# A change to a kernel

A Trainium2 kernel in raw Bass. Each change is traced through the code before it is run; then its result is given, and at the end why.

## The inputs

From the reference program:

~~~python
kernel_name = 'mk_decoder_preln_d2_seqx_r8_765c23'
~~~

The reference program's inputs, by name, type and shape:

~~~text
x: float32 [16, 64, 128]
ctx_1024: float32 [16, 64, 128]
fside_BxSx4_0: float32 [16, 64, 4]
L0_attn_Wr: float32 [1024, 128]
L0_attn_br: float32 [1024]
L0_attn_Wk: float32 [1024, 128]
L0_attn_bk: float32 [1024]
L0_attn_Wv: float32 [1024, 128]
L0_attn_bv: float32 [1024]
L0_attn_Wo: float32 [128, 1024]
L0_attn_bo: float32 [128]
L0_attn_time_decay: float32 [1024]
L0_attn_U: float32 [1024]
L0_xattn_Wq: float32 [1024, 128]
L0_xattn_bq: float32 [1024]
L0_xattn_Wk: float32 [1024, 128]
L0_xattn_bk: float32 [1024]
L0_xattn_Wv: float32 [1024, 128]
L0_xattn_bv: float32 [1024]
L0_xattn_Wo: float32 [128, 1024]
L0_xattn_bo: float32 [128]
L0_xattn_Wg: float32 [16, 8]
L0_xattn_bg: float32 [16]
L0_ffn_w_gate: float32 [384, 128]
L0_ffn_w_up: float32 [384, 128]
L0_ffn_w_down: float32 [128, 384]
L1_attn_W_qkv: float32 [128, 384]
L1_attn_b_qkv: float32 [384]
L1_xattn_Wq: float32 [128, 16, 8]
L1_xattn_Wk: float32 [128, 16, 8]
L1_xattn_Wv: float32 [128, 16, 8]
L1_xattn_Wo: float32 [16, 8, 128]
L1_ffn_rhs: float32 [128, 128]
~~~

## The kernel

This version passes the check below. Parts that the changes do not touch are left out, as marked.

~~~python
import math
from contextlib import ExitStack
import numpy as np
import concourse.bass as bass
from concourse import mybir
F32 = mybir.dt.float32
BF16 = mybir.dt.bfloat16
ALU = mybir.AluOpType
ACT = mybir.ActivationFunctionType
AX = mybir.AxisListType
P = 128
B, S, D = 16, 64, 128
TOK = B * S
HALF = TOK // 2
TILES = TOK // P
H = 16
NCH = 8
HID = 3
BLK = 32
LN_EPS = 1e-5
MAGIC = 12582912.0
QMAX16 = 32767.0
TWO_PI_HI = 6.28125
TWO_PI_LO = 2.0 * math.pi - 6.28125
PI_IN = 3.1415925
CONST_COLS = dict(ident=128, mean=128, t_rem=64, scan_mask=512, head_mask=16, half_mask=2, q_delta=16, pick=135, j_mask=8, phase=1,
                  turn=1)
PAR_COLS = dict(br=8, bk=8, bv=8, td=8, u=8, bo=1, xbq=8, xbk=8, xbv=8, xbo=1, bg=2, wg=16, abq=1, abk=1, abv=16,
                box_n=256)
def offsets(cols):
    at, found = 0, {}
    for name, n in cols.items():
        found[name] = (at, at + n)
        at += n
    return found, at
CONST_AT, CONST_N = offsets(CONST_COLS)
PAR_AT, PAR_N = offsets(PAR_COLS)
class Semaphores:
    pass
def build_program(nc, xT, ctxT, boxes, rkvo, par_in, const_in, xw_in, ffn_in, l1_in, out, g_scratch):
    with ExitStack() as ctx:
        def sb(name, shape, dt=F32):
            return ctx.enter_context(nc.sbuf_tensor(name, shape, dt))
        def sem(name):
            return ctx.enter_context(nc.semaphore(name))
        pA, pB, pC, pD = (ctx.enter_context(nc.psum_tensor(n, [P, 1024], F32)) for n in ("pA", "pB", "pC", "pD"))
# ... lines 47 to 62 left out
        def c(name):
            a, b = CONST_AT[name]
            return const[:, a:b]
        def p(name, i=None, n=1):
            a, b = PAR_AT[name]
            return par[:, a:b] if i is None else par[:, bass.ds(a + i, n)]
        ident, mean_w = c("ident"), c("mean")
        def carver(arena):
            at = [0]
            def carve(n):
                at[0] += n
                assert at[0] <= arena.shape[1], at[0]
                return arena[:, at[0] - n:at[0]]
            return carve
        cg = carver(arena_a)
        feat = cg(4096)
        turns = cg(4096)
        g_sb = cg(8192)
        raw_m = g_sb[:, 0:4096]
        box_m = cg(1024)
        cb = carver(arena_b)
        xnp = cb(B * (S + 2)).rearrange("p (b s) -> p b s", b=B)
        x_mix = [xn, xc, sq]
        wbuf = [cb(512) for _ in range(2)]
        z_sb = [cb(HALF) for _ in range(2)]
        er = [cb(HALF) for _ in range(2)]
        eu = [cb(HALF) for _ in range(2)]
        e_sh = [cb(HALF + 1) for _ in range(2)]
        ev_sh = [cb(HALF + 1) for _ in range(2)]
        euv = [cb(HALF) for _ in range(2)]
        sum_e = [cb(HALF) for _ in range(2)]
        sum_ev = [cb(HALF) for _ in range(2)]
        y_sb = [cb(HALF) for _ in range(2)]
        ca = carver(arena_a)
        ctx_b = [ca(P) for _ in range(2)]
        q_x = [ca(NCH * P).rearrange("p (c t) -> p c t", c=NCH) for _ in range(2)]
        k_bd = [ca(NCH * 2 * P).rearrange("p (c s t) -> p c s t", c=NCH, s=2) for _ in range(2)]
        v_bd = [[ca(NCH * 130).rearrange("p (c s d) -> p c s d", c=NCH, s=2) for _ in range(2)] for _ in range(2)]
        s_x = [ca(1024) for _ in range(2)]
        pt_x = [ca(1024).rearrange("p (c t) -> p c t", c=NCH) for _ in range(2)]
        on_x = [ca(1024) for _ in range(2)]
        ot_x = [ca(1024).rearrange("p (c t) -> p c t", c=NCH) for _ in range(2)]
# ... lines 105 to 133 left out
        r8T = sb("r8T", [P, P], BF16)
        r8 = sb("r8", [P, P], BF16)
        r_diag = cq(P)
        r_row = cq(P)
        yo = cq(TOK)
        s = Semaphores()
        s.par_in = sem("par_in")
        s.const_in = sem("const_in")
        s.x_in = sem("x_in")
        s.boxes_in = sem("boxes_in")
        s.xw_in = sem("xw_in")
        s.ffn_in = sem("ffn_in")
        s.l1_in = sem("l1_in")
        s.w_in0 = sem("w_in0")
        s.w_in1 = sem("w_in1")
        s.g_out = sem("g_out")
        s.g_in = sem("g_in")
        s.ctx_in0 = sem("ctx_in0")
        s.ctx_in1 = sem("ctx_in1")
        s.out_out = sem("out_out")
        s.consts_set = sem("consts_set")
        s.par_set = sem("par_set")
        s.bd_zero = sem("bd_zero")
        s.dve_step = sem("dve_step")
        s.box_a = sem("box_a")
        s.box_b = sem("box_b")
        s.box_wh = sem("box_wh")
        s.box_abs = sem("box_abs")
        s.box_ln = sem("box_ln")
        s.box_m = sem("box_m")
        s.box_t = sem("box_t")
# ... lines 165 to 179 left out
        s.k_psum = sem("k_psum")
        s.v_psum = sem("v_psum")
        s.r_psum = sem("r_psum")
        s.z_done = sem("z_done")
        s.e_done = sem("e_done")
        s.eu_done = sem("eu_done")
        s.er_done = sem("er_done")
        s.e_clip = sem("e_clip")
        s.eu_clip = sem("eu_clip")
        s.er_clip = sem("er_clip")
        s.ev_done = sem("ev_done")
        s.euv_done = sem("euv_done")
        s.sume_done = sem("sume_done")
# ... lines 193 to 198 left out
        s.y_done = sem("y_done")
        s.o_acc = sem("o_acc")
# ... lines 201 to 266 left out
        s.t_ss = sem("t_ss")
        s.t_ln = sem("t_ln")
        s.t_rs = sem("t_rs")
        s.t_q3 = sem("t_q3")
        s.t_qT = sem("t_qT")
        s.t_qTs = sem("t_qTs")
        s.t_mm = sem("t_mm")
        s.t_y = sem("t_y")
        s.r_t = sem("r_t")
        s.r_q = sem("r_q")
        s.r_qs = sem("r_qs")
        s.r_dg = sem("r_dg")
        s.r_row_p = sem("r_row_p")
        s.r_row_s = sem("r_row_s")
        w_in = [s.w_in0, s.w_in1]
        ctx_in = [s.ctx_in0, s.ctx_in1]
        ctx1_in = [s.ctx1_in0, s.ctx1_in1]
        def half(t, h):
            return t[:, h * HALF:(h + 1) * HALF]
        def heads(t, n=H):
            return t.rearrange("p (h k) -> p h k", h=n)
        def cols(t, n):
            return t.unsqueeze(2).to_broadcast([t.shape[0], t.shape[1], n])
        def rows(t, n):
            return t.unsqueeze(1).to_broadcast([t.shape[0], n, t.shape[1]])
        def o_place(cc):
            return (pD, 130 * cc) if cc < 3 else (pD, 512 + 130 * (cc - 3)) if cc < 6 else (pB, 512 + 130 * (cc - 6))
        block = ctx.enter_context(nc.Block())
        def run_steps(eng, step, n=TILES):
            step(0, 0, True, False)
            step(1, 1, True, True)
            with eng.Fori(2, n - 1, 2) as t:
                step(t, 0, True, True)
                step(t + 1, 1, True, True)
            step(n, 0, False, True)
        def run_chunks(eng, step):
            for n in range(4):
                step(n, n // 2, n % 2, n // 2 % 2, True, n > 0, n)
            with eng.Fori(2, NCH - 1, 2) as ch:
                for j in range(4):
                    step(2 * ch + j, ch + j // 2, j % 2, j // 2 % 2, True, True, 99)
            step(2 * NCH, NCH, 0, 0, False, True, 99)
        @block.sync
        def _(sp):
            sp.dma_start(raw_m, boxes.partition_broadcast(P)).then_inc(s.boxes_in, 16)
            sp.dma_start(x[:], xT).then_inc(s.x_in, 16)
            sp.dma_start(par[:], par_in).then_inc(s.par_in, 16)
            sp.dma_start(const[:], const_in).then_inc(s.const_in, 16)
            sp.dma_start(wbuf[0], rkvo[0]).then_inc(w_in[0], 16)
            sp.dma_start(wbuf[1], rkvo[1]).then_inc(w_in[1], 16)
            sp.dma_start(xw[:], xw_in).then_inc(s.xw_in, 16)
            sp.dma_start(ffn_w[:], ffn_in).then_inc(s.ffn_in, 16)
            sp.dma_start(l1w[:], l1_in).then_inc(s.l1_in, 16)
            with sp.Fori(2, NCH - 1, 2) as ch:
                for j in range(2):
                    sp.wait_ge(s.o_acc, 2 * (ch + j) - 2)
                    sp.dma_start(wbuf[j], rkvo[bass.ds(ch + j, 1)].rearrange("o p n -> p (o n)")).then_inc(w_in[j], 16)
            sp.wait_ge(s.g_out, 16 * 16)
            sp.dma_start(logg[:], g_scratch.rearrange("(t p) k -> p t k", p=P)).then_inc(s.g_in, 16)
            sp.wait_ge(s.g_log, 2)
            for j in range(2):
                sp.dma_start(ctx_b[j], ctxT[:, j * P:(j + 1) * P]).then_inc(ctx_in[j], 16)
            with sp.Fori(2, TILES - 1, 2) as t:
                for j in range(2):
                    sp.wait_ge(s.vx_psum, 2 * (t + j) - 2)
                    sp.dma_start(ctx_b[j], ctxT[:, bass.ds((t + j) * P, P)]).then_inc(ctx_in[j], 16)
            sp.wait_ge(s.a_vp, TILES)
            for j in range(2):
                sp.dma_start(xb1[j], ctxT[:, j * P:(j + 1) * P]).then_inc(ctx1_in[j], 16)
            with sp.Fori(2, TILES - 1, 2) as t:
                for j in range(2):
                    sp.wait_ge(s.a_vp, TILES + t + j - 1)
                    sp.dma_start(xb1[j], ctxT[:, bass.ds((t + j) * P, P)]).then_inc(ctx1_in[j], 16)
            for h in range(2):
                sp.wait_ge(s.t_y, h + 1)
                sp.dma_start(out.rearrange("(t p) d -> p t d", p=P)[:, 4 * h:4 * h + 4, :],
                             half(yo, h).rearrange("p (t d) -> p t d", d=D)).then_inc(s.out_out, 16)
            sp.wait_ge(s.out_out, 32)
        @block.tensor
        def _(pe):
            def mm(o, l, r, start=True, stop=True, **kw):
                return nc.tensor.matmul(o, l, r, start=start, stop=stop, **kw)
            def layer_norm(n, ready):
                ready()
                for h in range(2):
                    mm(half(pA, h), mean_w, half(x, h)).then_inc(s.ln_mean, 1)
                for h in range(2):
                    pe.wait_ge(s.ln_sq, 2 * n + h + 1)
                    mm(half(pB, h), mean_w, half(sq, h)).then_inc(s.ln_var, 1)
            pe.wait_ge(s.gw_set, 1)
            for cc in range(2):
                for j in range(8):
# ... lines 359 to 362 left out
                    if n >= 4:
                        pe.wait_ge(s.g_clip, n - 3)
                    mm(bank, turns[:, cc * P:(cc + 1) * P], feat[:, j * HALF:(j + 1) * HALF]).then_inc(s.g_psum, 1)
            def ready0():
                pe.wait_ge(s.x_in, 16)
                pe.wait_ge(s.const_in, 16)
            layer_norm(0, ready0)
            pe.wait_ge(s.g_clip, 16)
            for h in range(2):
                mm(half(pD, h), ident, half(x, h), stop=False, skip_group_check=True)
            def rwkv(n, ch, h, u, front, back, n_static):
                if front:
                    if h == 0:
                        pe.wait_ge(w_in[u], 16 * (n_static // 4 + 1) if n_static < 99 else 8 * (ch - u) + 16)
                    if n_static < 2:
                        pe.wait_ge(s.mix_done, 3 * h + 3)
                    else:
                        pe.wait_ge(s.eu_done, n - 1)
                    mm(half(pA, h), wbuf[u][:, 128:256], half(x_mix[1], h)).then_inc(s.k_psum, 1)
                    if n_static >= 2:
                        pe.wait_ge(s.euv_done, n - 1)
                    mm(half(pB, h), wbuf[u][:, 256:384], half(x_mix[2], h)).then_inc(s.v_psum, 1)
                    if n_static >= 2:
                        pe.wait_ge(s.er_done, n - 1)
                    mm(half(pC, h), wbuf[u][:, 0:128], half(x_mix[0], h)).then_inc(s.r_psum, 1)
                if back:
                    pe.wait_ge(s.y_done, n)
                    ub = u if h == 1 else 1 - u
                    mm(half(pD, 1 - h), wbuf[ub][:, 384:512], y_sb[1 - h], start=False, stop=False,
                       skip_group_check=True).then_inc(s.o_acc, 1)
            run_chunks(pe, rwkv)
            layer_norm(1, lambda: pe.wait_ge(s.x1_done, 2))
            pe.wait_ge(s.xw_in, 16)
            wq, wk, wv, wo = (xw[:, 1024 * i:1024 * (i + 1)] for i in range(4))
            for cc in range(NCH):
                last = mm(pD[:, 512:513], wo[:, cc * P:(cc + 1) * P], p("xbv", cc), start=cc == 0, stop=cc == NCH - 1)
            last.then_inc(s.bo2_psum, 1)
            pe.wait_ge(s.bo2_done, 1)
            pe.wait_ge(s.ln_done, 4)
            def xattn(t, u, front, back):
                peeled = isinstance(t, int)
                v = 1 - u
                if back:
                    pe.wait_ge(s.s_done, t)
                    if not peeled or t >= 2:
                        pe.wait_ge(s.ot_done, t - 1)
                    for cc in range(NCH):
                        last = nc.tensor.transpose(pB[:, cc * P:(cc + 1) * P], s_x[v][:, cc * P:(cc + 1) * P], ident)
                    last.then_inc(s.t_psum, 1)
                if front:
# ... lines 413 to 467 left out
            def spread_max(n):
                pe.wait_ge(s.f_amax, n + 1)
                nc.tensor.transpose(pD[0:1, 512:640], small[:, 0:1], ident).then_inc(s.f_tr, 1)
                pe.wait_ge(s.f_gmax, n + 1)
                mm(pD[:, 640:641], ones_row, small[0:1, 1:2]).then_inc(s.f_bc, 1)
            ones_row = c("mean")[0:1, :]
            spread_max(0)
# ... lines 475 to 491 left out
            def attention(base, cross):
                wq1, wk1, wv1 = ((l1w[:, (3 * cross + i) * P:(3 * cross + i + 1) * P]) for i in range(3))
                def step(t, u, front, back):
                    peeled = isinstance(t, int)
                    v = 1 - u
# ... lines 497 to 504 left out
                    if front:
# ... lines 506 to 512 left out
                        mm(pC[:, 512:640], wq1, xn[:, bass.ds(t * P, P)])
                        mm(pC[:, 640:768], wk1, xb1[u]).then_inc(s.a_qk, 1)
                        for b in range(2):
                            for sl in range(2):
# ... lines 517 to 539 left out
                    if back:
# ... lines 541 to 546 left out
                        if cross:
                            nc.tensor.transpose(pD[:, 768:896], on1[v], ident).then_inc(s.a_to, 1)
                            pe.wait_ge(s.a_ot, t)
                            mm(pD[:, 896:1024], l1w[:, 6 * P:7 * P], ot1[v]).then_inc(s.a_wo, 1)
                return step
            pe.wait_ge(s.l1_in, 16)
# ... lines 553 to 557 left out
            run_steps(pe, attention(TILES, 1))
            nc.tensor.transpose(pC[:, 0:P], l1w[:, 7 * P:8 * P], ident).then_inc(s.r_t, 1)
            pe.wait_ge(s.r_q, 1)
            r_t16 = pC[:, 128:192].bitcast(BF16)
            nc.tensor.transpose(r_t16, r8T[:], ident16[:]).then_inc(s.r_qs, 1)
            pe.wait_ge(s.r_dg, 1)
            mm(pC[:, 256:384], mean_w, r_diag).then_inc(s.r_row_p, 1)
            pe.wait_ge(s.a_x, 2 * TILES)
            for h in range(2):
# ... lines 567 to 584 left out
        def _(act):
            def layer_norm(n):
                for h in range(2):
                    act.wait_ge(s.ln_xc, 2 * n + h + 1)
                    nc.scalar.activation(half(sq, h), half(xc, h), ACT.Square).then_inc(s.ln_sq, 1)
                for h in range(2):
                    act.wait_ge(s.ln_var, 2 * n + h + 1)
                    nc.scalar.activation(half(sq, h), half(pB, h), ACT.Ln, bias=eps[:]).then_inc(s.ln_ln, 1)
                    act.wait_ge(s.ln_ln, 2 * n + h + 1)
                    nc.scalar.activation(half(sq, h), half(sq, h), ACT.Exp, scale=-0.5).then_inc(s.ln_rstd, 1)
            TABLES = "natural_log_exp_and_others"
            nc.scalar.preload_act_table_set(TABLES)
            act.wait_ge(s.consts_set, 1)
            act.wait_ge(s.box_abs, 1)
            act.wait_ge(s.box_wh, 1)
# ... lines 600 to 602 left out
            nc.scalar.preload_act_table_set(TABLES)
            for cc in range(2):
                act.wait_ge(s.g_clip, 8 * cc + 8)
                nc.scalar.activation(g_sb[:, 4096 * cc:4096 * (cc + 1)], g_sb[:, 4096 * cc:4096 * (cc + 1)],
                                     ACT.Ln).then_inc(s.g_log, 1)
                act.wait_ge(s.g_log, cc + 1)
                for a in range(8):
                    act.dma_start(g_scratch.rearrange("(b o q) (h m) -> h q (b o) m", o=4, q=16, m=S)[8 * cc + a],
                                  g_sb[16 * a:16 * a + 16, 4096 * cc:4096 * (cc + 1)].rearrange("p (k m) -> p k m", m=S))\
                        .then_inc(s.g_out, 16)
            layer_norm(0)
            act.wait_ge(s.par_set, 3)
            def rwkv(n, ch, h, u, front, back, n_static):
                if front:
                    n1 = n + 1 if isinstance(n, int) else act.to_reg(n + 1)
                    act.wait_ge(s.par_in, 16)
                    act.wait_ge(s.z_done, n1)
                    if n_static >= 2:
                        act.wait_ge(s.sume_done, n - 1)
                    nc.scalar.activation(e_sh[h][:, 1:HALF + 1], z_sb[h], ACT.Exp, bias=p("bk", ch)).then_inc(s.e_done, 1)
                    act.wait_ge(s.par_set, 3)
                    act.wait_ge(s.k_psum, n1)
                    if n_static >= 2:
                        act.wait_ge(s.euv_done, n - 1)
                        act.wait_ge(s.b_done, n - 1)
                    nc.scalar.activation(eu[h], half(pA, h), ACT.Exp, bias=der[:, bass.ds(8 + ch, 1)])\
                        .then_inc(s.eu_done, 1)
                if back:
                    act.wait_ge(s.d_done, n)
                    nc.scalar.activation(er[1 - h], er[1 - h], ACT.Ln).then_inc(s.d_log, 1)
                    act.wait_ge(s.d_log, n)
                    nc.scalar.activation(er[1 - h], er[1 - h], ACT.Exp, scale=-1.0).then_inc(s.d_inv, 1)
                if front:
                    act.wait_ge(s.par_set, 3)
                    act.wait_ge(s.r_psum, n1)
                    if n_static >= 2:
                        act.wait_ge(s.y_done, n - 1)
                    nc.scalar.activation(er[h], half(pC, h), ACT.Exp, bias=der[:, bass.ds(16 + ch, 1)], scale=-1.0)\
                        .then_inc(s.er_done, 1)
            run_chunks(act, rwkv)
            layer_norm(1)
            act.wait_ge(s.bd_zero, 8)
            def xattn(t, u, front, back):
                peeled = isinstance(t, int)
                v = 1 - u
                if back:
                    act.wait_ge(s.t_psum, t)
                    nc.scalar.activation(pt_x[v].rearrange("p c t -> p (c t)"), pB[:, :], ACT.Exp).then_inc(s.pt_done, 1)
                if front:
                    act.wait_ge(s.kx_psum, t + 1)
# ... lines 653 to 669 left out
                if back:
                    act.wait_ge(s.to_psum, t)
                    nc.scalar.activation(ot_x[v].rearrange("p c t -> p (c t)"), pB[:, :], ACT.Copy).then_inc(s.ot_done, 1)
            run_steps(act, xattn)
            layer_norm(2)
# ... lines 675 to 683 left out
            act.wait_ge(s.f_rec, 2)
            nc.scalar.activation(gate, gate, ACT.Identity, scale=small[:, 12:13], bias=small[:, 8:9]).then_inc(s.f_q1, 1)
            act.wait_ge(s.f_q3, 2)
            nc.scalar.activation(sig, gate, ACT.Sigmoid, scale=small[:, 10:11]).then_inc(s.h_sig, 1)
            nc.scalar.preload_act_table_set(TABLES)
            act.wait_ge(s.f_rec, 3)
            nc.scalar.activation(up, up, ACT.Identity, scale=small[:, 22:23], bias=small[:, 8:9]).then_inc(s.f_q1, 1)
            act.wait_ge(s.f_rec, 4)
            nc.scalar.activation(gate, gate, ACT.Identity, scale=small[:, 32:33], bias=small[:, 8:9]).then_inc(s.f_q1, 1)
            act.wait_ge(s.f_rec, 5)
            nc.scalar.activation(gate, gate, ACT.Identity, scale=small[:, 42:43], bias=small[:, 8:9]).then_inc(s.f_q1, 1)
            def attention(base, cross):
                def step(t, u, front, back):
                    v, n = 1 - u, base + t
                    if back:
                        act.wait_ge(s.a_tp, n)
                        nc.scalar.activation(pt1[v].rearrange("p c t -> p (c t)"), pB[:, :], ACT.Exp).then_inc(s.a_pt, 1)
                        if cross:
                            act.wait_ge(s.a_to, n)
                            nc.scalar.activation(ot1[v], pD[:, 768:896], ACT.Copy).then_inc(s.a_ot, 1)
                return step
# ... lines 705 to 708 left out
            for h in range(2):
                act.wait_ge(s.t_x, h + 1)
                nc.scalar.activation(half(xt, h), half(pA, h), ACT.Copy).then_inc(s.t_xs, 1)
            for h in range(2):
                act.wait_ge(s.t_xc, h + 1)
                nc.scalar.activation(half(sqt, h), half(xct, h), ACT.Square).then_inc(s.t_sq, 1)
                act.wait_ge(s.t_ss, h + 1)
                st = small[:, 128 + 8 * h:132 + 8 * h]
                nc.scalar.activation(st, st, ACT.Ln, bias=eps[:], scale=1.0 / D).then_inc(s.t_ln, 1)
                act.wait_ge(s.t_ln, h + 1)
                nc.scalar.activation(st, st, ACT.Exp, scale=-0.5).then_inc(s.t_rs, 1)
            for h in range(2):
                act.wait_ge(s.t_qT, h + 1)
                nc.scalar.activation(half(q8T, h), half(pB, h).bitcast(BF16)[:, 0:HALF], ACT.Copy).then_inc(s.t_qTs, 1)
        @block.gpsimd
        def _(pool):
            g = nc.gpsimd
            g.memset(eps[:], LN_EPS)
            g.memset(small[:, 8:9], MAGIC).then_inc(s.consts_set, 1)
            g.memset(xnp[:, :, 0:1], 0.0)
            g.memset(xnp[:, :, S + 1:S + 2], 0.0)
            for h in range(2):
                g.memset(e_sh[h][:, 0:1], 0.0)
                last = g.memset(ev_sh[h][:, 0:1], 0.0)
            last.then_inc(s.consts_set, 1)
            f4 = feat.rearrange("p (b o m) -> p b o m", b=B, o=4)
            m_wh = box_m[64:128].rearrange("p (b m) -> p b m", b=B).unsqueeze(2).to_broadcast([64, B, 4, S])
            n_wh = small_n[64:128, 0:64].rearrange("p (b o) -> p b o", b=B).unsqueeze(3).to_broadcast([64, B, 4, S])
            pool.wait_ge(s.consts_set, 2)
            pool.wait_ge(s.box_a, 1)
            pool.wait_ge(s.box_b, 1)
            g.tensor_tensor(f4[64:128], m_wh, n_wh, ALU.mult).then_inc(s.box_wh, 1)
            pool.wait_ge(s.box_ln, 1)
            g.tensor_scalar(feat, feat, 100.0, None, ALU.mult).then_inc(s.box_m, 1)
            pool.wait_ge(s.box_m, 1)
            pool.wait_ge(s.const_in, 16)
            g.tensor_scalar(turns, feat, 1.0 / (2 * math.pi), c("turn"), ALU.mult, ALU.add).then_inc(s.box_t, 1)
            pool.wait_ge(s.box_t, 1)
            g.tensor_scalar(turns, turns, MAGIC, MAGIC, ALU.add, ALU.subtract).then_inc(s.box_k, 1)
            def rwkv(n, ch, h, u, front, back, n_static):
                if not front:
                    return
                n1 = n + 1 if isinstance(n, int) else pool.to_reg(n + 1)
                pool.wait_ge(s.consts_set, 2)
                pool.wait_ge(s.eu_done, n1)
                g.tensor_scalar(eu[h], eu[h], math.exp(-20.0), math.exp(10.0), ALU.max, ALU.min).then_inc(s.eu_clip, 1)
                pool.wait_ge(s.eu_clip, n + 1)
                pool.wait_ge(s.sume_done, n + 1)
                g.tensor_tensor(sum_e[h], sum_e[h], eu[h], ALU.add).then_inc(s.b_done, 1)
                pool.wait_ge(s.euv_done, n + 1)
                pool.wait_ge(s.sumev_done, n + 1)
                g.tensor_tensor(sum_ev[h], sum_ev[h], euv[h], ALU.add).then_inc(s.a_done, 1)
                pool.wait_ge(s.consts_set, 2)
                pool.wait_ge(s.er_done, n + 1)
                g.tensor_scalar(er[h], er[h], 2.0 ** 43, None, ALU.min).then_inc(s.er_clip, 1)
            run_chunks(pool, rwkv)
            pool.wait_ge(s.g_out, 16 * 16)
            for u in range(2):
                g.memset(k_bd[u].rearrange("p c s t -> p (c s t)"), 0.0).then_inc(s.ones_set, 1)
                for b in range(2):
                    g.memset(v_bd[u][b].rearrange("p c s d -> p (c s d)"), 0.0).then_inc(s.ones_set, 1)
            pool.wait_ge(s.ones_set, 6)
            for u in range(2):
                for b in range(2):
                    for sl in range(2):
                        g.memset(v_bd[u][b][64 * sl:64 * sl + 64, :, sl, 64:65], 1.0).then_inc(s.bd_zero, 1)
            pool.wait_ge(s.bd_zero, 8)
            pool.wait_ge(s.x3_done, 2)
            for u in range(2):
                for b in range(2):
                    g.memset(v1[u][b].rearrange("p c s d -> p (c s d)"), 0.0).then_inc(s.a_ones, 1)
            pool.wait_ge(s.a_ones, 4)
            for u in range(2):
                for b in range(2):
                    for sl in range(2):
                        g.memset(v1[u][b][64 * sl:64 * sl + 64, :, sl, 8:9], 1.0).then_inc(s.a_ones, 1)
            pool.wait_ge(s.a_ones, 12)
            def attention(base, cross):
                def step(t, u, front, back):
                    if not front:
                        return
                    peeled, n = isinstance(t, int), base + t
                    if not cross:
                        if peeled and t == 0:
                            pool.wait_ge(s.ln_done, 8)
                        if not peeled or t >= 2:
                            pool.wait_ge(s.a_vp, n - 1)
                        g.tensor_copy(xb1[u], xn[:, bass.ds(t * P, P)]).then_inc(s.xb_done, 1)
                    pool.wait_ge(s.a_kb, n + 1)
                    if not peeled or n >= 2:
                        pool.wait_ge(s.a_s, n - 1)
                    g.tensor_tensor(km1[u][:, 11:H, :], rows(kb1[u], 5), cols(c("head_mask")[:, 11:H], P), ALU.mult)\
                        .then_inc(s.a_kp, 1)
# ... lines 802 to 805 left out
        def _(dve):
            v_ = nc.vector
            linked = [0]
            def link(ins):
                linked[0] += 1
                ins.then_inc(s.dve_step, 1)
                dve.wait_ge(s.dve_step, linked[0])
            def layer_norm(n, out_of):
                for h in range(2):
                    dve.wait_ge(s.ln_mean, 2 * n + h + 1)
                    v_.tensor_tensor(half(xc, h), half(x, h), half(pA, h), ALU.subtract).then_inc(s.ln_xc, 1)
                for h in range(2):
                    dve.wait_ge(s.ln_rstd, 2 * n + h + 1)
                    o, split = out_of(h)
                    a, b = half(xc, h), half(sq, h)
                    if split:
                        a, b = (t.rearrange("p (b s) -> p b s", s=S) for t in (a, b))
                    v_.tensor_tensor(o, a, b, ALU.mult).then_inc(s.ln_done, 1)
            dve.wait_ge(s.par_in, 16)
            n4 = p("box_n").rearrange("p (b o k) -> p b o k", b=B, o=4)
            sn = small_n[:, 0:64].rearrange("p (b o) -> p b o", b=B)
# ... lines 827 to 856 left out
            link(v_.scalar_tensor_tensor(feat[0:64], feat[0:64], -1.0, feat[0:64], ALU.mult, ALU.max))
            v_.tensor_scalar(feat[0:64], feat[0:64], 0.001, None, ALU.max).then_inc(s.box_abs, 1)
            v_.tensor_scalar(der[:, 0:8], p("td"), 0.0, -1.0, ALU.max, ALU.mult).then_inc(s.par_set, 1)
            v_.tensor_tensor(der[:, 8:16], p("u"), p("bk"), ALU.add).then_inc(s.par_set, 1)
            v_.tensor_scalar(der[:, 16:24], p("br"), -1.0, None, ALU.mult).then_inc(s.par_set, 1)
            dve.wait_ge(s.const_in, 16)
            v_.tensor_copy(ident16[:], ident).then_inc(s.par_set, 1)
            dve.wait_ge(s.x_in, 16)
            dve.wait_ge(s.consts_set, 2)
            layer_norm_first = lambda h: (xnp[:, 8 * h:8 * h + 8, 1:S + 1], True)
            dve.wait_ge(s.box_k, 1)
            link(v_.scalar_tensor_tensor(feat, turns, -TWO_PI_HI, feat, ALU.mult, ALU.add))
            link(v_.scalar_tensor_tensor(feat, turns, -TWO_PI_LO, feat, ALU.mult, ALU.add))
            link(v_.tensor_scalar(feat, feat, c("phase"), PI_IN, ALU.add, ALU.min))
            v_.tensor_scalar(feat, feat, -PI_IN, None, ALU.max).then_inc(s.box_cl, 1)
            v_.tensor_tensor(turns[:, 0:256].rearrange("p (h q) -> p h q", h=H), cols(p("wg"), 16),
                             rows(c("q_delta"), H), ALU.mult).then_inc(s.gw_set, 1)
# ... lines 874 to 882 left out
            for h in range(2):
# ... lines 884 to 886 left out
                for i in range(3):
                    o = half(x_mix[i], h).rearrange("p (b s) -> p b s", s=S)
                    link(v_.tensor_scalar(o, nxt, 1.0 - weights[i], None, ALU.mult))
                    n += 1
                    v_.scalar_tensor_tensor(o, prev, weights[i], o, ALU.mult, ALU.add).then_inc(s.mix_done, 1)
            dve.wait_ge(s.par_set, 4)
            t_rem = rows(c("t_rem"), 8)
            def rwkv(n, ch, h, u, front, back, n_static):
                if front:
                    dve.wait_ge(s.k_psum, n + 1)
                    if n_static >= 2:
                        dve.wait_ge(s.e_done, n - 1)
                    v_.scalar_tensor_tensor(z_sb[h].rearrange("p (b s) -> p b s", b=8), t_rem, der[:, bass.ds(ch, 1)],
                                            half(pA, h).rearrange("p (b s) -> p b s", b=8), ALU.mult, ALU.add)\
                        .then_inc(s.z_done, 1)
                if back:
                    dve.wait_ge(s.b_done, n)
                    dve.wait_ge(s.er_clip, n)
                    v_.scalar_tensor_tensor(er[1 - h], er[1 - h], 1.0, sum_e[1 - h], ALU.add, ALU.mult)\
                        .then_inc(s.d_done, 1)
                if front:
                    dve.wait_ge(s.e_done, n + 1)
                    e = e_sh[h][:, 1:HALF + 1]
                    v_.tensor_scalar(e, e, math.exp(-20.0), math.exp(10.0), ALU.max, ALU.min).then_inc(s.e_clip, 1)
                    dve.wait_ge(s.v_psum, n + 1)
                    dve.wait_ge(s.e_clip, n + 1)
                    v_.scalar_tensor_tensor(ev_sh[h][:, 1:HALF + 1], half(pB, h), p("bv", ch), e, ALU.add, ALU.mult)\
                        .then_inc(s.ev_done, 1)
                    v_.tensor_tensor_scan(sum_e[h], e_sh[h][:, 0:HALF], c("scan_mask"), 0.0, ALU.add, ALU.mult)\
                        .then_inc(s.sume_done, 1)
                    dve.wait_ge(s.ev_done, n + 1)
                    if n_static >= 2:
                        dve.wait_ge(s.a_done, n - 1)
                    dve.wait_ge(s.eu_clip, n + 1)
                    v_.scalar_tensor_tensor(euv[h], half(pB, h), p("bv", ch), eu[h], ALU.add, ALU.mult)\
                        .then_inc(s.euv_done, 1)
                    v_.tensor_tensor_scan(sum_ev[h], ev_sh[h][:, 0:HALF], c("scan_mask"), 0.0, ALU.add, ALU.mult)\
                        .then_inc(s.sumev_done, 1)
                if back:
                    dve.wait_ge(s.d_inv, n)
                    dve.wait_ge(s.a_done, n)
                    if n_static >= 3:
                        dve.wait_ge(s.o_acc, n - 2)
                    v_.tensor_tensor(y_sb[1 - h], sum_ev[1 - h], er[1 - h], ALU.mult).then_inc(s.y_done, 1)
            run_chunks(dve, rwkv)
            for h in range(2):
                dve.wait_ge(s.o_acc, 2 * NCH)
                v_.tensor_scalar(half(x, h), half(pD, h), p("bo"), None, ALU.add).then_inc(s.x1_done, 1)
            dve.wait_ge(s.x1_done, 2)
            layer_norm(1, lambda h: (half(xn, h), False))
            dve.wait_ge(s.bo2_psum, 1)
            v_.tensor_scalar(der[:, 24:25], pD[:, 512:513], p("xbo"), None, ALU.add).then_inc(s.bo2_done, 1)
            dve.wait_ge(s.bo2_done, 1)
            dve.wait_ge(s.g_in, 16)
            def xattn(t, u, front, back):
                peeled = isinstance(t, int)
                v = 1 - u
# ... lines 944 to 964 left out
                if front:
# ... lines 966 to 972 left out
                    mx = small[:, 80:96]
                    v_.tensor_reduce(mx, heads(s_x[u]), axis=AX.X, op=ALU.max).then_inc(s.s_max, 1)
                    dve.wait_ge(s.s_max, t + 1)
                    v_.tensor_tensor(heads(s_x[u]), heads(s_x[u]), cols(mx, S), ALU.subtract).then_inc(s.s_done, 1)
# ... lines 977 to 993 left out
            def amax(src, n):
                v_.tensor_reduce(small[:, 0:1], src, axis=AX.X, op=ALU.max, apply_absolute_value=True)\
                    .then_inc(s.f_amax, 1)
            def scale_of(n, factor, base):
                dve.wait_ge(s.f_tr, n + 1)
                v_.tensor_reduce(small[0:1, 1:2], pD[0:1, 512:640], axis=AX.X, op=ALU.max).then_inc(s.f_gmax, 1)
                dve.wait_ge(s.f_bc, n + 1)
                if factor is None:
# ... lines 1002 to 1006 left out
                v_.tensor_scalar(small[:, base + 2:base + 3], small[:, base + 1:base + 2],
                                 1.0 if factor is None else factor, None, ALU.mult).then_inc(s.f_rec, 1)
                dve.wait_ge(s.f_rec, n + 1)
            def clip(dst, n):
                link(v_.tensor_scalar(dst, dst, MAGIC, QMAX16, ALU.subtract, ALU.min))
                v_.tensor_scalar(dst, dst, -QMAX16 - 1.0, None, ALU.max).then_inc(s.f_q3, 1)
            dve.wait_ge(s.ln_done, 6)
            amax(xn[:], 0)
# ... lines 1015 to 1046 left out
            for h in range(2):
                dve.wait_ge(s.h_psum, 4 * HID + h + 1)
                v_.tensor_tensor(half(x, h), half(x, h), half(pA, h), ALU.add).then_inc(s.x3_done, 1)
            dve.wait_ge(s.x3_done, 2)
            def attention(base, cross):
                def step(t, u, front, back):
                    peeled, v, n = isinstance(t, int), 1 - u, base + t
                    if front:
# ... lines 1055 to 1058 left out
                        if cross:
                            v_.tensor_scalar(q1[u], pC[:, 512:640], 8.0 ** -0.5, None, ALU.mult).then_inc(s.a_q, 1)
                            v_.tensor_copy(kb1[u], pC[:, 640:768]).then_inc(s.a_kb, 1)
                        else:
                            v_.tensor_scalar(q1[u], pC[:, 512:640], p("abq"), None, ALU.add).then_inc(s.a_q, 1)
                            v_.tensor_scalar(kb1[u], pC[:, 640:768], p("abk"), None, ALU.add).then_inc(s.a_kb, 1)
                        dve.wait_ge(s.a_kb, n + 1)
                        v_.tensor_tensor(km1[u][:, 0:11, :], rows(kb1[u], 11), cols(c("head_mask")[:, 0:11], P),
# ... lines 1067 to 1091 left out
                    if front:
                        dve.wait_ge(s.a_s, n + 1)
                        mx = small[:, 112:128]
                        v_.tensor_reduce(mx, heads(pA[:, :]), axis=AX.X, op=ALU.max).then_inc(s.a_max, 1)
                        dve.wait_ge(s.a_max, n + 1)
                        v_.tensor_tensor(heads(s1[u]), heads(pA[:, :]), cols(mx, S), ALU.subtract).then_inc(s.a_sd, 1)
                    if back:
                        xs = x[:, bass.ds((t - 1) * P, P)]
# ... lines 1100 to 1125 left out
            link(v_.tensor_scalar(rT, rT, MAGIC, 127.0, ALU.subtract, ALU.min))
            v_.tensor_scalar(r8T[:], rT, -127.0, None, ALU.max).then_inc(s.r_q, 1)
            dve.wait_ge(s.r_qs, 1)
            dve.wait_ge(s.r_row_p, 1)
            v_.tensor_copy(r8[:], pC[:, 128:192].bitcast(BF16))
            v_.tensor_copy(r_row, pC[:, 256:384]).then_inc(s.r_row_s, 1)
            def tiles4(t, h):
                return half(t, h).rearrange("p (t d) -> p t d", d=D)
# ... lines 1134 to 1139 left out
            for h in range(2):
# ... lines 1141 to 1151 left out
                link(v_.tensor_scalar(half(xct, h), half(xct, h), MAGIC, MAGIC, ALU.add, ALU.subtract))
                v_.tensor_scalar(half(q8, h), half(xct, h), 127.0, -127.0, ALU.min, ALU.max).then_inc(s.t_q3, 1)
            dve.wait_ge(s.r_row_s, 1)
            for h in range(2):
# ... lines 1156 to 1160 left out
def constants():
    q = np.arange(P)
    found = dict(
        ident=np.eye(P),
        mean=np.full((P, P), 1.0 / D),
        t_rem=np.tile(S - 1.0 - np.arange(S), (P, 1)),
        scan_mask=np.tile(np.arange(HALF) % S != 0, (P, 1)),
# ... lines 1168 to 1176 left out
def kernel(**inputs):
# ... lines 1178 to 1180 left out
    def chunked(v):
        return v.reshape(-1, P).T
# ... lines 1183 to 1185 left out
    rkvo = np.stack([np.concatenate([
        a["L0_attn_Wr"][i:i + P].T, a["L0_attn_Wk"][i:i + P].T, a["L0_attn_Wv"][i:i + P].T,
        a["L0_attn_Wo"][:, i:i + P].T], axis=1) for i in range(0, NCH * P, P)])
    par = dict(
# ... lines 1190 to 1196 left out
        abv=np.tile(a["L1_attn_b_qkv"][2 * P:].reshape(H, 8).T, (16, 1)),
        box_n=np.tile(boxes.reshape(B, 4, 16, 4).transpose(2, 0, 1, 3).reshape(16, 256), (8, 1)),
# ... lines 1199 to 1213 left out
    args = [nc.dram_tensor(k, v.shape, F32, kind="ExternalInput").ap() for k, v in arrays.items()]
    out = nc.dram_tensor("out", (TOK, D), F32, kind="ExternalOutput").ap()
    g_scratch = nc.dram_tensor("g_scratch", (TOK, 1024), F32, kind="Internal").ap()
# ... lines 1217 to 1220 left out
~~~

## The check

Each version is built for the chip and then run in the instruction-level simulator with its race detector on. The run must end, and the outputs must be finite and agree with the reference within bounds. A version can fail by a data race, a semaphore race, a deadlock, NaN or inf, wrong values, a read of memory that it has not written, or a refusal by the build. The simulator fills memory that was never written with NaN and refuses most reads of bytes that still belong to an earlier tile.

## Change 1, to the kernel above

~~~diff
--- before.py
+++ after.py
@@ -83,7 +83,8 @@
         cb = carver(arena_b)
         xnp = cb(B * (S + 2)).rearrange("p (b s) -> p b s", b=B)
         x_mix = [xn, xc, sq]
-        wbuf = [cb(512) for _ in range(2)]
+        w_rkv = [cb(384) for _ in range(2)]
+        w_o = [cb(128) for _ in range(2)]
         z_sb = [cb(HALF) for _ in range(2)]
         er = [cb(HALF) for _ in range(2)]
         eu = [cb(HALF) for _ in range(2)]
@@ -146,6 +147,8 @@
         s.l1_in = sem("l1_in")
         s.w_in0 = sem("w_in0")
         s.w_in1 = sem("w_in1")
+        s.wo_in0 = sem("wo_in0")
+        s.wo_in1 = sem("wo_in1")
         s.g_out = sem("g_out")
         s.g_in = sem("g_in")
         s.ctx_in0 = sem("ctx_in0")
@@ -279,6 +282,7 @@
         s.r_row_p = sem("r_row_p")
         s.r_row_s = sem("r_row_s")
         w_in = [s.w_in0, s.w_in1]
+        wo_in = [s.wo_in0, s.wo_in1]
         ctx_in = [s.ctx_in0, s.ctx_in1]
         ctx1_in = [s.ctx1_in0, s.ctx1_in1]
         def half(t, h):
@@ -312,15 +316,19 @@
             sp.dma_start(x[:], xT).then_inc(s.x_in, 16)
             sp.dma_start(par[:], par_in).then_inc(s.par_in, 16)
             sp.dma_start(const[:], const_in).then_inc(s.const_in, 16)
-            sp.dma_start(wbuf[0], rkvo[0]).then_inc(w_in[0], 16)
-            sp.dma_start(wbuf[1], rkvo[1]).then_inc(w_in[1], 16)
+            for j in range(2):
+                sp.dma_start(w_rkv[j], rkvo[j, :, 0:384]).then_inc(w_in[j], 16)
+                sp.dma_start(w_o[j], rkvo[j, :, 384:512]).then_inc(wo_in[j], 16)
             sp.dma_start(xw[:], xw_in).then_inc(s.xw_in, 16)
             sp.dma_start(ffn_w[:], ffn_in).then_inc(s.ffn_in, 16)
             sp.dma_start(l1w[:], l1_in).then_inc(s.l1_in, 16)
             with sp.Fori(2, NCH - 1, 2) as ch:
                 for j in range(2):
+                    w = rkvo[bass.ds(ch + j, 1)].rearrange("o p n -> p (o n)")
+                    sp.wait_ge(s.r_psum, 2 * (ch + j) - 2)
+                    sp.dma_start(w_rkv[j], w[:, 0:384]).then_inc(w_in[j], 16)
                     sp.wait_ge(s.o_acc, 2 * (ch + j) - 2)
-                    sp.dma_start(wbuf[j], rkvo[bass.ds(ch + j, 1)].rearrange("o p n -> p (o n)")).then_inc(w_in[j], 16)
+                    sp.dma_start(w_o[j], w[:, 384:512]).then_inc(wo_in[j], 16)
             sp.wait_ge(s.g_out, 16 * 16)
             sp.dma_start(logg[:], g_scratch.rearrange("(t p) k -> p t k", p=P)).then_inc(s.g_in, 16)
             sp.wait_ge(s.g_log, 2)
@@ -377,20 +385,24 @@
                     if n_static < 2:
                         pe.wait_ge(s.mix_done, 3 * h + 3)
                     else:
+                        pe.wait_ge(s.z_done, n - 1)
                         pe.wait_ge(s.eu_done, n - 1)
-                    mm(half(pA, h), wbuf[u][:, 128:256], half(x_mix[1], h)).then_inc(s.k_psum, 1)
+                    mm(half(pA, h), w_rkv[u][:, 128:256], half(x_mix[1], h)).then_inc(s.k_psum, 1)
                     if n_static >= 2:
                         pe.wait_ge(s.euv_done, n - 1)
-                    mm(half(pB, h), wbuf[u][:, 256:384], half(x_mix[2], h)).then_inc(s.v_psum, 1)
+                    mm(half(pB, h), w_rkv[u][:, 256:384], half(x_mix[2], h)).then_inc(s.v_psum, 1)
                     if n_static >= 2:
                         pe.wait_ge(s.er_done, n - 1)
-                    mm(half(pC, h), wbuf[u][:, 0:128], half(x_mix[0], h)).then_inc(s.r_psum, 1)
-                if back:
-                    pe.wait_ge(s.y_done, n)
-                    ub = u if h == 1 else 1 - u
-                    mm(half(pD, 1 - h), wbuf[ub][:, 384:512], y_sb[1 - h], start=False, stop=False,
-                       skip_group_check=True).then_inc(s.o_acc, 1)
+                    mm(half(pC, h), w_rkv[u][:, 0:128], half(x_mix[0], h)).then_inc(s.r_psum, 1)
+                if n_static >= 2:
+                    if h == 0:
+                        pe.wait_ge(wo_in[1 - u], 16 * ((n_static - 2) // 4 + 1) if n_static < 99 else 8 * (ch + u))
+                    pe.wait_ge(s.y_done, n - 1)
+                    mm(half(pD, h), w_o[1 - u], y_sb[h], start=False, stop=False, skip_group_check=True)\
+                        .then_inc(s.o_acc, 1)
             run_chunks(pe, rwkv)
+            pe.wait_ge(s.y_done, 2 * NCH)
+            mm(half(pD, 1), w_o[1], y_sb[1], start=False, stop=False, skip_group_check=True).then_inc(s.o_acc, 1)
             layer_norm(1, lambda: pe.wait_ge(s.x1_done, 2))
             pe.wait_ge(s.xw_in, 16)
             wq, wk, wv, wo = (xw[:, 1024 * i:1024 * (i + 1)] for i in range(4))
@@ -615,11 +627,6 @@
             def rwkv(n, ch, h, u, front, back, n_static):
                 if front:
                     n1 = n + 1 if isinstance(n, int) else act.to_reg(n + 1)
-                    act.wait_ge(s.par_in, 16)
-                    act.wait_ge(s.z_done, n1)
-                    if n_static >= 2:
-                        act.wait_ge(s.sume_done, n - 1)
-                    nc.scalar.activation(e_sh[h][:, 1:HALF + 1], z_sb[h], ACT.Exp, bias=p("bk", ch)).then_inc(s.e_done, 1)
                     act.wait_ge(s.par_set, 3)
                     act.wait_ge(s.k_psum, n1)
                     if n_static >= 2:
@@ -627,6 +634,11 @@
                         act.wait_ge(s.b_done, n - 1)
                     nc.scalar.activation(eu[h], half(pA, h), ACT.Exp, bias=der[:, bass.ds(8 + ch, 1)])\
                         .then_inc(s.eu_done, 1)
+                    act.wait_ge(s.par_in, 16)
+                    act.wait_ge(s.z_done, n1)
+                    if n_static >= 2:
+                        act.wait_ge(s.sume_done, n - 1)
+                    nc.scalar.activation(e_sh[h][:, 1:HALF + 1], z_sb[h], ACT.Exp, bias=p("bk", ch)).then_inc(s.e_done, 1)
                 if back:
                     act.wait_ge(s.d_done, n)
                     nc.scalar.activation(er[1 - h], er[1 - h], ACT.Ln).then_inc(s.d_log, 1)
@@ -748,19 +760,12 @@
             def rwkv(n, ch, h, u, front, back, n_static):
                 if not front:
                     return
-                n1 = n + 1 if isinstance(n, int) else pool.to_reg(n + 1)
-                pool.wait_ge(s.consts_set, 2)
-                pool.wait_ge(s.eu_done, n1)
-                g.tensor_scalar(eu[h], eu[h], math.exp(-20.0), math.exp(10.0), ALU.max, ALU.min).then_inc(s.eu_clip, 1)
                 pool.wait_ge(s.eu_clip, n + 1)
                 pool.wait_ge(s.sume_done, n + 1)
                 g.tensor_tensor(sum_e[h], sum_e[h], eu[h], ALU.add).then_inc(s.b_done, 1)
                 pool.wait_ge(s.euv_done, n + 1)
                 pool.wait_ge(s.sumev_done, n + 1)
                 g.tensor_tensor(sum_ev[h], sum_ev[h], euv[h], ALU.add).then_inc(s.a_done, 1)
-                pool.wait_ge(s.consts_set, 2)
-                pool.wait_ge(s.er_done, n + 1)
-                g.tensor_scalar(er[h], er[h], 2.0 ** 43, None, ALU.min).then_inc(s.er_clip, 1)
             run_chunks(pool, rwkv)
             pool.wait_ge(s.g_out, 16 * 16)
             for u in range(2):
@@ -900,11 +905,15 @@
                                             half(pA, h).rearrange("p (b s) -> p b s", b=8), ALU.mult, ALU.add)\
                         .then_inc(s.z_done, 1)
                 if back:
+                    dve.wait_ge(s.er_done, n)
+                    v_.tensor_scalar(er[1 - h], er[1 - h], 2.0 ** 43, None, ALU.min).then_inc(s.er_clip, 1)
                     dve.wait_ge(s.b_done, n)
                     dve.wait_ge(s.er_clip, n)
                     v_.scalar_tensor_tensor(er[1 - h], er[1 - h], 1.0, sum_e[1 - h], ALU.add, ALU.mult)\
                         .then_inc(s.d_done, 1)
                 if front:
+                    dve.wait_ge(s.eu_done, n + 1)
+                    v_.tensor_scalar(eu[h], eu[h], math.exp(-20.0), math.exp(10.0), ALU.max, ALU.min).then_inc(s.eu_clip, 1)
                     dve.wait_ge(s.e_done, n + 1)
                     e = e_sh[h][:, 1:HALF + 1]
                     v_.tensor_scalar(e, e, math.exp(-20.0), math.exp(10.0), ALU.max, ALU.min).then_inc(s.e_clip, 1)
~~~

### Trace

1. Hunks.
- `wbuf` (2×512) becomes `w_rkv` (2×384) and `w_o` (2×128) in `arena_b`.
- New semaphores `wo_in0`, `wo_in1`; list `wo_in`.
- SP: each weight load is split in two; `w_rkv` refill waits `r_psum`, `w_o` refill waits `o_acc`.
- PE: adds a `z_done` wait before the k matmul; the o matmul at step n now takes `y_sb[h]` into `half(pD, h)` with `w_o[1 - u]`; one trailing o matmul.
- ACT: the `eu` Exp (reads `half(pA, h)`) moves ahead of the `e_sh` Exp.
- Pool: `eu` clip and `er` clip removed, with their waits on `consts_set`, `eu_done`, `er_done`.
- DVE: receives both clips.

2. Space and operands. 2×384+2×128 = 1024 columns, as before, so later carves keep their offsets. The DVE clips are in place on SBUF fp32. The DMA sources are column slices with a contiguous last dim, 128 partitions. Two more semaphores: the skipped lines hide part of the list, but lines 139 to 280 hold about 142, below the 256 on the core, of which some are reserved.

3. Step numbering. Step n has ch = n//2, h = n%2, u = ch%2; n = 0..15 front, n = 16 back only with ch = 8, u = 0, h = 0.

4. o matmul indices. At step n it handles y of step n-2, chunk ch-1, buffer (ch-1)%2 = 1-u. `y_done` for step m is raised in the back of step m+1, giving count m+1; `pe.wait_ge(s.y_done, n - 1)` covers m = n-2. Steps 2..16 give y0..y14; the trailing matmul gives y15 with `y_sb[1]`, chunk 7, `w_o[1]`, after `y_done` ≥ 16. Total `o_acc` = 16 = `2 * NCH`. The order of accumulation is unchanged.

5. `wo_in` counts. n=2: `wo_in[1 - u]` with u=1 is `wo_in[0]`, value 16·(0+1) = 16, chunk 0. n=4 (ch 2, u 0): `wo_in[1]` ≥ 8·2 = 16, chunk 1. n=6 (ch 3, u 1): `wo_in[0]` ≥ 32, chunk 2, its second load. n=14 (ch 7): `wo_in[0]` ≥ 64, chunk 6, fourth load. n=16: `wo_in[1]` ≥ 64, chunk 7; this also covers the trailing matmul. All match.

6. SP refills. `w_rkv[j]` for chunk c waits `r_psum` ≥ 2c-2: the r matmul of step 2c-3, the last reader of chunk c-2. The k and v matmuls of that step come earlier on PE, and the Trainium skill's page "PSUM — Partial Sum Buffer" states that matmuls start and complete in program order. `w_o[j]` for chunk c waits `o_acc` ≥ 2c-2: y of steps up to 2c-3, the last use of chunk c-2. Is there a cycle? For c=2, `o_acc` ≥ 2 is reached at PE step 3, which needs only the initial loads. For c=3, SP first waits `r_psum` ≥ 4 (step 3), then `o_acc` ≥ 4 (step 5, needing `w_rkv` chunk 2, already issued). For c=4, `r_psum` ≥ 6, `o_acc` ≥ 6 at step 7, needing `w_o` chunk 2 and `w_rkv` chunk 3, both issued. Each semaphore has one DMA in flight, since the previous load was waited by PE before the gating increment.

7. `y_sb` reuse. DVE step n writes `y_sb[1 - h]` (y of n-1) after `o_acc` ≥ n-2, i.e. y of n-3 consumed, at PE step n-1. That PE step needs `y_done` ≥ n-2, from DVE step n-1. No cycle.

8. `er` chain. ACT writes `er[h]` at step n, `er_done` = n+1. DVE step n+1 waits `er_done` ≥ n+1, clips, waits `er_clip` ≥ n+1, then multiplies. ACT step n+1 waits `d_done` ≥ n+1. ACT's next write of the slot waits `y_done` ≥ n-1 as before. Closed.

9. `eu` chain. DVE waits `eu_done` ≥ n+1 before the clip; Pool and the `euv` op wait `eu_clip` ≥ n+1. ACT's write at step n waits `euv_done` and `b_done` ≥ n-1. Liveness: ACT eu(n) needs `k_psum`, `euv_done`(n-2), `b_done`(n-2), all earlier work. The removed `consts_set` waits on Pool: Pool already passed `pool.wait_ge(s.consts_set, 2)` before its box work.

10. `pA` write after read. PE's k matmul of step n now waits both `z_done` and `eu_done` ≥ n-1, so both readers of step n-2 are finished. Sound.

11. `pA` readers against each other. `half(pA, h)` is 512 fp32 columns, exactly one 2 KiB bank on all 128 partitions. Two engines read it in step n:
- DVE: `dve.wait_ge(s.k_psum, n + 1)` then `scalar_tensor_tensor(z_sb[h]..., half(pA, h)...)`.
- ACT: `act.wait_ge(s.k_psum, n1)` then `activation(eu[h], half(pA, h), ACT.Exp, ...)`.
Before the change ACT passed `act.wait_ge(s.z_done, n1)` ahead of both activations, so the DVE read had completed before the ACT read began. After the change that wait stands behind the `eu` Exp. Does another line order the two?

12. Step 0: ACT's waits before the `eu` Exp are `par_set` ≥ 3 and `k_psum` ≥ 1. DVE's waits are `par_set` ≥ 4 and `k_psum` ≥ 1. Both start on the same increment of the k matmul. Step 4: ACT waits `euv_done` ≥ 3, `b_done` ≥ 3, `k_psum` ≥ 5, none of which follows z(4); its previous `z_done` wait was for 4, z(3), the other bank. DVE waits `e_done` ≥ 3, from ACT step 2, and its last `eu_done` wait was for 4, eu(3). `dve.wait_ge(s.eu_done, n + 1)` comes after the z op. Nothing orders the two reads in any step.

13. Is a read beside a read harmful? The Trainium skill's page "PSUM — Partial Sum Buffer" states that two engines on the same bank and quadrant at once raise the PSUM collision error, reads against reads included, with a ScalarE read against a VectorE read measured on every execute, and colliding readers getting wrong data. Here it is the same bank and the same bytes, on all four quadrants. This is a bank conflict, first at step 0 on bank 0 of `pA`.

14. Remaining PSUM use. `pB` is read only by DVE, `pC` only by ACT in this loop; `pD` is read by DVE after `o_acc` ≥ 16. No further overlap.

15. Weighing. Counts, refills and liveness all close; the arithmetic is unchanged. The one open fault is the unordered ACT and DVE read of `half(pA, h)`, present from step 0 on every trip. The remaining doubt is whether the race detector reports a read beside a read in one bank; if it follows the bank rule, the run should stop with a PSUM bank conflict.

Verdict before the run: it fails with a data race (chance of passing: 30 in 100).

### Result

The version failed with a data race.

~~~text
PsumBankConflict: PSUM bank conflict (core 0): DVE READ(pA) and the earlier Activation READ(pA) both use PSUM bank 0, partitions 0-31, and nothing orders them: the earlier instruction is Activation instruction #27 and engine DVE is only synchronized with Activation instructions through #26.
Prior Instruction I-1370 : ACT Activation wait:S[k_psum]>=1 out=[dt.float32@arena_b_set+4128:[[13000, 128], [1, 512]]] in=[dt.float32@pA_set:[[1024, 128], [1, 512]], dt.float32@der_set+8:[[40, 128], [1, 1]], 1, 0] func=ActivationFunctionType.Exp  update:S[eu_done]++1
Current Instruction I-2135 : DVE TensorScalarPtr wait:S[k_psum]>=1 out=[dt.float32@arena_b_set+2080:[[13000, 128], [1, 512]]] in=[dt.float32@const_set+256:[[1011, 128], [0, 8], [1, 64]], dt.float32@der_set:[[40, 128], [1, 1]], dt.float32@pA_set:[[1024, 128], [1, 512]]] op0=AluOpType.mult reverse0=False op1=AluOpType.add reverse1=False apply_transpose=False is_tensor_scalar_addr=False is_scalar_tensor_tensor=True is_tensor_tensor_scan=False negate_second_output=False  update:S[z_done]++1
~~~

## Trying a fix

Steps 11 to 13 found this fault. In the message, Activation I-1370 is the `eu` Exp and DVE I-2135 the `z_sb` op; both wait only `k_psum` >= 1 and read `pA` bank 0. ACT's displaced `z_done` wait must stand before the `eu` Exp again.

~~~diff
--- before.py
+++ after.py
@@ -630,4 +630,5 @@
                     act.wait_ge(s.par_set, 3)
                     act.wait_ge(s.k_psum, n1)
+                    act.wait_ge(s.z_done, n1)
                     if n_static >= 2:
                         act.wait_ge(s.euv_done, n - 1)
@@ -636,5 +637,4 @@
                         .then_inc(s.eu_done, 1)
                     act.wait_ge(s.par_in, 16)
-                    act.wait_ge(s.z_done, n1)
                     if n_static >= 2:
                         act.wait_ge(s.sume_done, n - 1)
~~~

The `eu` Exp now follows z of its own step, so the two `pA` reads are ordered on every trip, and the later `e_sh` Exp inherits the wait. No cycle arises: z(n) needs `k_psum` n+1 and `e_done` n-1, neither from `eu` of step n. No count or space changes. The remaining risk is a second fault in the split loads or moved clips that the early stop hid; their recounted waits close. Chance of passing: 90 in 100.

The patched version passed the check.

The run confirms that the order cures the fault; the patched version was not run on a chip. Some order is needed, since both engines read one bank. With this one the `eu` Exp also waits for all that VectorE runs before the `z_sb` op of its step, and it stays ahead of the `e_sh` Exp. `dve.wait_ge(s.eu_done, n + 1)` before the `z_sb` op would order them too (not run), so the `z_done` wait is one choice and not the only one.

## Why change 1 failed

The rule that decides the case comes from the Trainium skill's page "PSUM — Partial Sum Buffer": two engines may not touch one bank and quadrant at once, reads beside reads included. The page reports error status 1004 and wrong data for colliding readers, so the kernel could go wrong on a chip as well (not run). In the passing kernel, `act.wait_ge(s.z_done, n1)` stood ahead of the `e_sh` and `eu` activations and kept the readers apart.

The trace in hindsight. Steps 11 to 13 decided it, and they hold. One detail of step 7 is false: `y_done` ≥ n-2 comes from DVE step n-2, not n-1, since the back of DVE step n raises the count to n; its finding of no cycle stands. In step 8 the bound `y_done` ≥ n-1 holds with n as the step of that next write. The result settles the doubt of step 15: the detector does report a read beside a read in one bank, first at bank 0. The semaphore total in step 2 rested on left-out lines; the build accepted the kernel. The split weight loads, the delayed o matmul of steps 4 to 7 and the clips moved to VectorE stand unchanged in the patched version, which passed.

To carry over. When instructions are reordered on an engine, check whether a wait that moves with them was keeping two engines' accesses to one PSUM bank and quadrant apart, reads as well as writes; a wait placed for an SBUF operand may also be the only order between two PSUM readers.
